# A change to a kernel

A Trainium2 kernel in Tile for eight cores. Each change is traced through the code before it is run; then its result is given, and at the end why.

## The inputs

From the reference program:

~~~python
kernel_name = 'mk_sandwich_d1_jaxref_r4_893377'
~~~

The reference program's inputs, by name, type and shape, before any split over the cores:

~~~text
L0_attn_x: bfloat16 [16, 512, 256]
L0_attn_qkv_w: bfloat16 [256, 768]
L0_attn_qkv_b: bfloat16 [768]
L0_attn_rq_w: bfloat16 [256, 64]
L0_attn_rq_b: bfloat16 [64]
L0_attn_rkv_w: bfloat16 [256, 128]
L0_attn_rkv_b: bfloat16 [128]
L0_attn_rout_w: bfloat16 [64, 256]
L0_attn_rout_b: bfloat16 [256]
L0_attn_out_w: bfloat16 [256, 256]
L0_attn_out_b: bfloat16 [256]
L0_attn_gl_w: bfloat16 [16, 1]
L0_attn_gr_w: bfloat16 [16, 1]
L0_ffn_gate_w: bfloat16 [8, 256]
L0_ffn_w_gate: bfloat16 [8, 256, 352]
L0_ffn_w_up: bfloat16 [8, 256, 352]
L0_ffn_w_down: bfloat16 [8, 352, 256]
L0_ffn_sw_gate: bfloat16 [256, 704]
L0_ffn_sw_up: bfloat16 [256, 704]
L0_ffn_sw_down: bfloat16 [704, 256]
~~~

## The kernel

This version passes the check below.

~~~python
import concourse.bass as bass
from concourse.replica_groups import PhysicalAddress, get_dma_mask_from_physical, logical_to_physical_core_id
import concourse.tile as tile
from concourse import mybir
BF = mybir.dt.bfloat16
F32 = mybir.dt.float32
I32 = mybir.dt.int32
U32 = mybir.dt.uint32
U16 = mybir.dt.uint16
A = mybir.AluOpType
ACT = mybir.ActivationFunctionType
X = mybir.AxisListType.X
NT = 8
EPS = 1e-5
def input_shard_spec():
    return {"L0_attn_x": (("core_a", "core_b", "hbm"), None, None)}
def kernel(tc, ins, outs):
    nc = tc.nc
    V, S, G, T = nc.vector, nc.scalar, nc.gpsimd, nc.tensor
    sb = tc.sbuf_pool(name="sb", bufs=1)
    wk = tc.sbuf_pool(name="wk", bufs=2)
    ps_ = tc.psum_pool(name="ps", bufs=1)
    dr = tc.tile_pool(name="dram", bufs=1, space=bass.MemoryType.DRAM)
    with sb as sb, wk as wk, ps_ as psum, dr as dram:
        BANKS = {"A": 4, "L": 1, "V": 1, "M": 1, "N": 1}
        def bank(tag, dt=F32):
            return psum.tile([128, 512 if dt is F32 else 1024], dt, name="p" + tag, tag="p" + tag, bufs=BANKS[tag])
        turn = [0]
        def bankS(dt=F32):
            turn[0] += 1
            return bank("VLMN"[turn[0] % 4], dt)
        x = sb.tile([128, NT, 256], BF, name="x")
        xin = ins["L0_attn_x"].rearrange("b (t p) d -> p (b t) d", p=128)
        nc.sync.dma_start(out=x[:, 0:4], in_=xin[:, 0:4])
        attw = sb.tile([128, 3584], BF, name="attw", tag="hsw")
        wqkv = attw[:, 0:1536].rearrange("p (k f) -> p k f", k=2)
        nc.sync.dma_start(out=wqkv, in_=ins["L0_attn_qkv_w"].rearrange("(k p) f -> p k f", p=128))
        nc.sync.dma_start(out=x[:, 4:8], in_=xin[:, 4:8])
        wrq = sb.tile([128, 2, 64], BF, name="wrq")
        nc.sync.dma_start(out=wrq[:], in_=ins["L0_attn_rq_w"].rearrange("(k p) f -> p k f", p=128))
        wrkv = sb.tile([128, 2, 128], BF, name="wrkv")
        nc.sync.dma_start(out=wrkv[:], in_=ins["L0_attn_rkv_w"].rearrange("(k p) f -> p k f", p=128))
        brow = sb.tile([1, 768 + 64 + 128 + 256 + 32], BF, name="brow")
        O_RQ, O_RKV, O_OUT, O_GL, O_GR = 768, 832, 960, 1216, 1232
        nc.sync.dma_start(out=brow[:, 0:768], in_=ins["L0_attn_qkv_b"].rearrange("(o f) -> o f", o=1))
        nc.sync.dma_start(out=brow[:, O_RQ:O_RQ + 64], in_=ins["L0_attn_rq_b"].rearrange("(o f) -> o f", o=1))
        nc.sync.dma_start(out=brow[:, O_RKV:O_RKV + 128], in_=ins["L0_attn_rkv_b"].rearrange("(o f) -> o f", o=1))
        nc.sync.dma_start(out=brow[:, O_OUT:O_OUT + 256], in_=ins["L0_attn_out_b"].rearrange("(o f) -> o f", o=1))
        nc.sync.dma_start(out=brow[:, O_GL:O_GL + 16], in_=ins["L0_attn_gl_w"].rearrange("f o -> o f"))
        nc.sync.dma_start(out=brow[:, O_GR:O_GR + 16], in_=ins["L0_attn_gr_w"].rearrange("f o -> o f"))
        wro = sb.tile([128, 256], BF, name="wro")
        V.memset(wro[:], 0.0)
        for h in range(4):
            nc.sync.dma_start(out=wro[32 * h:32 * h + 16], in_=ins["L0_attn_rout_w"][16 * h:16 * h + 16, :])
        brr = attw[0:1, 2560:2816]
        nc.sync.dma_start(out=brr, in_=ins["L0_attn_rout_b"].rearrange("(o f) -> o f", o=1))
        wo = sb.tile([128, 2, 256], BF, name="wo")
        nc.sync.dma_start(out=wo[:], in_=ins["L0_attn_out_w"].rearrange("(k p) f -> p k f", p=128))
        gw = sb.tile([8, 256], BF, name="gw")
        nc.sync.dma_start(out=gw[:], in_=ins["L0_ffn_gate_w"][:, :])
        swg = sb.tile([128, 2, 704], BF, name="swg")
        swu = sb.tile([128, 2, 704], BF, name="swu")
        swd = sb.tile([128, 6, 256], BF, name="swd")
        weg = sb.tile([128, 8, 2, 352], BF, name="weg")
        weu = sb.tile([128, 8, 2, 352], BF, name="weu")
        wed = sb.tile([128, 8, 3, 256], BF, name="wed")
        def load_ffn():
            nc.sync.dma_start(out=swg[:], in_=ins["L0_ffn_sw_gate"].rearrange("(k p) f -> p k f", p=128))
            nc.sync.dma_start(out=swu[:], in_=ins["L0_ffn_sw_up"].rearrange("(k p) f -> p k f", p=128))
            nc.sync.dma_start(out=swd[:, 0:5], in_=ins["L0_ffn_sw_down"][0:640].rearrange("(k p) f -> p k f", p=128))
            nc.sync.dma_start(out=swd[0:64, 5], in_=ins["L0_ffn_sw_down"][640:704])
            nc.sync.dma_start(out=weg[:].rearrange("p e k f -> p (e k) f"), in_=ins["L0_ffn_w_gate"].rearrange("e (k p) f -> p (e k) f", p=128))
            nc.sync.dma_start(out=weu[:].rearrange("p e k f -> p (e k) f"), in_=ins["L0_ffn_w_up"].rearrange("e (k p) f -> p (e k) f", p=128))
            for j in range(2):
                nc.sync.dma_start(out=wed[:, :, j], in_=ins["L0_ffn_w_down"][:, 128 * j:128 * j + 128].rearrange("e p f -> p e f"))
            nc.sync.dma_start(out=wed[32:128, :, 2], in_=ins["L0_ffn_w_down"][:, 256:352].rearrange("e p f -> p e f"))
        xbuf = dram.tile([8192, 260], U16, name="xbuf")
        zrow = sb.tile([128, 260], U16, name="zrow")
        V.memset(zrow[:], 0)
        nc.sync.dma_start(out=xbuf[:].rearrange("(p r) c -> p r c", p=128), in_=zrow[:].unsqueeze(1).to_broadcast([128, 64, 260]))
        load_ffn()
        G.memset(wed[0:32, :, 2], 0.0)
        ones = sb.tile([128, 128], BF, name="ones")
        V.memset(ones[:], 1.0)
        onesf = sb.tile([128, 8], F32, name="onesf")
        V.memset(onesf[:], 1.0)
        ident = sb.tile([128, 128], BF, name="ident")
        G.affine_select(ident[:], ones[:, 0:128], pattern=[[1, 128]], compare_op=A.is_equal, fill=0.0, base=0, channel_multiplier=-1)
        zf = sb.tile([128, 16], BF, name="zf")
        V.memset(zf[:], 0.0)
        lmask = sb.tile([128, 16], BF, name="lmask")
        G.affine_select(lmask[:], zf[:], pattern=[[-8, 16]], compare_op=A.is_ge, fill=-1e30, base=-8, channel_multiplier=1)
        warm = wk.tile([1, 1], F32, name="warm")
        S.activation(warm[:], onesf[0:1, 0:1], ACT.Exp)
        onec = sb.tile([128, 1], F32, name="onec")
        V.memset(onec[:], 1.0)
        z0 = sb.tile([128, 1], F32, name="z0")
        G.affine_select(z0[:], onec[:], pattern=[[0, 1]], compare_op=A.is_equal, fill=0.0, base=0, channel_multiplier=1)
        z8 = sb.tile([128, 1], F32, name="z8")
        G.affine_select(z8[:], onec[:], pattern=[[0, 1]], compare_op=A.is_ge, fill=0.0, base=-8, channel_multiplier=1)
        pc = sb.tile([128, 16], BF, name="pc")
        V.memset(pc[:], 0.125)
        poolm = sb.tile([128, 16], BF, name="poolm")
        G.affine_select(poolm[:], pc[:], pattern=[[-8, 16]], compare_op=A.is_ge, fill=0.0, base=0, channel_multiplier=1)
        G.affine_select(poolm[:], poolm[:], pattern=[[8, 16]], compare_op=A.is_ge, fill=0.0, base=7, channel_multiplier=-1)
        mhalf = sb.tile([128, 8], F32, name="mhalf")
        V.memset(mhalf[:], -0.5)
        mv1 = sb.tile([128, NT, 2], F32, name="mv1")
        rs1 = sb.tile([128, NT], F32, name="rs1")
        xn = sb.tile([128, NT, 256], BF, name="xn", tag="xnm")
        def rstd(out, var):
            n = var.shape[-1]
            tmp = wk.tile([128, 8], F32, name="lnv", bufs=4)
            G.tensor_scalar(tmp[:, 0:n], var, EPS, None, A.add)
            return G.tensor_tensor(out, tmp[:, 0:n], mhalf[:, 0:n], A.pow)
        def ln1(b):
            for t in range(4 * b, 4 * b + 4):
                st = wk.tile([128, 6], F32, name="st", bufs=4)
                V.bn_stats(st[:], x[:, t])
                V.bn_aggr(mv1[:, t], st[:])
            rstd(rs1[:, 4 * b:4 * b + 4], mv1[:, 4 * b:4 * b + 4, 1])
            for t in range(4 * b, 4 * b + 4):
                V.tensor_scalar(xn[:, t], x[:, t], mv1[:, t, 0:1], rs1[:, t:t + 1], A.subtract, A.mult)
        ln1(0)
        wkp = attw[:, 1536:2560].rearrange("p (k e f) -> p k e f", k=2, e=2)
        V.memset(wkp, 0.0)
        bpad = wk.tile([1, 3, 256], BF, name="bpad", tag="k2c", bufs=1)
        V.memset(bpad[:], 0.0)
        V.tensor_copy(bpad[:, 0], brow[:, 0:256])
        for e in range(2):
            eng = (V, G)[e]
            for k in range(2):
                eng.tensor_copy(wkp[:, k, e].rearrange("p (h e d) -> p h e d", e=2, d=16)[:, :, e], wqkv[:, k, 256:512].rearrange("p (h e d) -> p h e d", e=2, d=16)[:, :, e])
            V.tensor_copy(bpad[:, 1 + e].rearrange("p (h e d) -> p h e d", e=2, d=16)[:, :, e], brow[:, 256:512].rearrange("p (h e d) -> p h e d", e=2, d=16)[:, :, e])
        pb = bankS()
        for j in range(6):
            T.matmul(pb[:, j:j + 1], lhsT=bpad[:].rearrange("p a f -> p (a f)")[:, j * 128:(j + 1) * 128], rhs=ones[0:1, 0:1], start=True, stop=True)
        bqk = sb.tile([128, 6], F32, name="bqk")
        V.tensor_copy(bqk[:], pb[:, 0:6])
        wrqp = sb.tile([128, 2, 4, 32], BF, name="wrqp")
        wrkp = sb.tile([128, 2, 4, 32], BF, name="wrkp")
        brp = sb.tile([1, 3, 4, 32], BF, name="brp")
        G.memset(wrqp[:], 0.0)
        G.memset(wrkp[:], 0.0)
        V.memset(brp[:], 0.0)
        wrvp = sb.tile([128, 2, 4, 32], BF, name="wrvp")
        G.memset(wrvp[:], 0.0)
        G.tensor_copy(wrvp[:, :, :, 0:16], wrkv[:, :, 64:128].rearrange("p k (h d) -> p k h d", d=16))
        G.tensor_copy(wrqp[:, :, :, 0:16], wrq[:].rearrange("p k (h d) -> p k h d", d=16))
        G.tensor_copy(wrkp[:, :, :, 0:16], wrkv[:, :, 0:64].rearrange("p k (h d) -> p k h d", d=16))
        V.tensor_copy(brp[:, 0, :, 0:16], brow[:, O_RQ:O_RQ + 64].rearrange("p (h d) -> p h d", d=16))
        V.tensor_copy(brp[:, 1, :, 0:16], brow[:, O_RKV:O_RKV + 64].rearrange("p (h d) -> p h d", d=16))
        V.tensor_copy(brp[:, 2, :, 0:16], brow[:, O_RKV + 64:O_RKV + 128].rearrange("p (h d) -> p h d", d=16))
        pb = bankS()
        for j in range(3):
            T.matmul(pb[:, j:j + 1], lhsT=brp[:, j].rearrange("p h d -> p (h d)"), rhs=ones[0:1, 0:1], start=True, stop=True)
        brqk = sb.tile([128, 3], F32, name="brqk")
        V.tensor_copy(brqk[:], pb[:, 0:3])
        xnT = sb.tile([128, 2, 1024], BF, name="xnT")
        qT = sb.tile([128, 2, 1024], BF, name="qT", tag="qy")
        kT = sb.tile([128, 2, 2, 1024], BF, name="kT", tag="ky")
        vx = sb.tile([128, NT, 16, 18], BF, name="vx")
        V.memset(vx[:, :, :, 17:18], 1.0)
        rqT = sb.tile([128, 1024], BF, name="rqT")
        poolT = sb.tile([128, 2, 128], BF, name="poolT")
        rkbd = sb.tile([128, 2, 4, 64], BF, name="rkbd")
        G.memset(rkbd[:], 0.0)
        rvbd = sb.tile([128, 2, 4, 64], BF, name="rvbd")
        G.memset(rvbd[:], 0.0)
        rvo = sb.tile([128, 2, 2, 272], BF, name="rvo")
        def own(b, dt=F32):
            return bank("A", dt) if b else bankS(dt)
        def stage_a(b):
            bs = slice(512 * b, 512 * b + 512)
            pt = own(b, BF)
            pp = own(b)
            for k in range(2):
                if k:
                    pt = own(b, BF)
                for i in range(4):
                    t = 4 * b + i
                    T.transpose(pt[:, i * 128:(i + 1) * 128], xn[:, t, k * 128:(k + 1) * 128], ident[:])
                    T.matmul(pp[:, k * 64 + i * 16:k * 64 + i * 16 + 16], lhsT=xn[:, t, k * 128:(k + 1) * 128], rhs=poolm[:], start=True, stop=True)
                S.copy(xnT[:, k, bs], pt[:, 0:512])
            V.tensor_copy(poolT[:, :, b * 64:(b + 1) * 64], pp[:, 0:128].rearrange("p (k l) -> p k l", k=2))
            for j in range(6):
                w, g = divmod(j, 2)
                pq = own(b)
                for k in range(2):
                    lw = wqkv[:, k, g * 128:(g + 1) * 128] if w == 0 else wkp[:, k, w - 1, g * 128:(g + 1) * 128]
                    T.matmul(pq[:], lhsT=lw, rhs=xnT[:, k, bs], start=(k == 0), stop=(k == 1))
                bias = bqk[:, j:j + 1]
                if w == 0:
                    S.activation(qT[:, g, bs], pq[:], ACT.Identity, bias=bias)
                else:
                    V.tensor_scalar(kT[:, w - 1, g, bs], pq[:], bias, None, A.add)
        def stage_v(b):
            bs = slice(512 * b, 512 * b + 512)
            for i in range(4):
                t = 4 * b + i
                pv = own(b)
                for k in range(2):
                    T.matmul(pv[:, 0:272], lhsT=xnT[:, k, t * 128:(t + 1) * 128], rhs=wve[:, k].rearrange("p h d -> p (h d)"), start=(k == 0), stop=False)
                T.matmul(pv[:, 0:272], lhsT=ones[:, 0:128], rhs=bvr[:], start=False, stop=True)
                S.copy(vx[:, t, :, 0:17], pv[:, 0:272].rearrange("p (h d) -> p h d", d=17))
            pr = own(b)
            for k in range(2):
                T.matmul(pr[:], lhsT=wrqp[:, k].rearrange("p h d -> p (h d)"), rhs=xnT[:, k, bs], start=(k == 0), stop=(k == 1))
            V.tensor_scalar(rqT[:, bs], pr[:], brqk[:, 0:1], None, A.add)
            pr = own(b)
            for k in range(2):
                T.matmul(pr[:, 0:64], lhsT=wrkp[:, k].rearrange("p h d -> p (h d)"), rhs=poolT[:, k, b * 64:(b + 1) * 64], start=(k == 0), stop=(k == 1))
            for h in range(4):
                V.tensor_scalar(rkbd[32 * h:32 * h + 32, b, h], pr[32 * h:32 * h + 32, 0:64], brqk[32 * h:32 * h + 32, 1:2], None, A.add)
            pr = own(b)
            for k in range(2):
                T.matmul(pr[:, 0:64], lhsT=wrvp[:, k].rearrange("p h d -> p (h d)"), rhs=poolT[:, k, b * 64:(b + 1) * 64], start=(k == 0), stop=(k == 1))
            for h in range(4):
                V.tensor_scalar(rvbd[32 * h:32 * h + 32, b, h], pr[32 * h:32 * h + 32, 0:64], brqk[32 * h:32 * h + 32, 2:3], None, A.add)
            for j in range(2):
                pr = own(b)
                T.matmul(pr[:, 0:272], lhsT=rvbd[:, b, 2 * j:2 * j + 2].rearrange("p h l -> p (h l)"), rhs=wroe[:].rearrange("p h d -> p (h d)"), start=True, stop=True)
                S.copy(rvo[:, b, j], pr[:, 0:272])
        stage_a(0)
        ln1(1)
        pb = bankS()
        T.matmul(pb[:, 0:32], lhsT=ones[0:1, 0:128], rhs=brow[:, O_GL:O_GL + 32], start=True, stop=True)
        glr = sb.tile([128, 32], F32, name="glr")
        V.tensor_copy(glr[:], pb[:, 0:32])
        def ext(dst, src, n, off):
            sv = src.rearrange("p (h d) -> p h d", d=16)
            tmp = wk.tile([128, 16, 16], F32, name="exttmp", tag="k2b", bufs=2)
            V.tensor_tensor(tmp[0:n], sv, glr[0:n, off:off + 16].unsqueeze(1).to_broadcast([n, 16, 16]), A.mult)
            red = wk.tile([128, 16], F32, name="extred")
            V.tensor_reduce(red[0:n], tmp[0:n], X, A.add)
            V.tensor_copy(dst[:, :, 16], red[0:n])
            V.tensor_copy(dst[:, :, 0:16], sv)
        wve = sb.tile([128, 2, 16, 17], BF, name="wve")
        for k in range(2):
            ext(wve[:, k], wqkv[:, k, 512:768], 128, 0)
        bve = attw[0:1, 2816:3088].rearrange("p (h d) -> p h d", d=17)
        ext(bve, brow[:, 512:768], 1, 0)
        wroe = sb.tile([128, 16, 17], BF, name="wroe")
        ext(wroe[:], wro[:], 128, 16)
        bre = attw[0:1, 3088:3360].rearrange("p (h d) -> p h d", d=17)
        ext(bre, brr, 1, 16)
        def spread(row, name):
            n = row.shape[-1]
            pb = bankS()
            T.matmul(pb[:, 0:n], lhsT=ones[0:1, 0:128], rhs=row, start=True, stop=True)
            r = sb.tile([128, n], BF, name=name)
            S.activation(r[:], pb[:, 0:n], ACT.Copy, scale=1.0 / 128)
            return r
        bvr = spread(attw[0:1, 2816:3088], "bvr")
        brer = spread(attw[0:1, 3088:3360], "brer")
        bor = spread(brow[:, O_OUT:O_OUT + 256], "bor")
        sums = sb.tile([128, NT, 16, 2], F32, name="sums")
        x2 = sb.tile([128, NT, 256], F32, name="x2")
        c1 = sb.tile([128, NT], F32, name="c1")
        xn2T = sb.tile([128, 2, 1024], BF, name="xn2T")
        xlg = sb.tile([128, NT, 8], F32, name="xlg")
        lgs = sb.tile([128, NT, 8], F32, name="lgs")
        rs2 = sb.tile([128, NT], F32, name="rs2")
        xrow = sb.tile([128, NT, 2, 260], U16, name="xrow")
        PT = sb.tile([128, 4, 16, 256], BF, name="PT", tag="big32")
        amask = sb.tile([128, 2, 256], BF, name="amask")
        V.memset(amask[:], 0.0)
        G.affine_select(amask[:, :, 0:128], amask[:, :, 0:128], pattern=[[0, 2], [1, 128]], compare_op=A.is_gt, fill=-3.0e38, base=0, channel_multiplier=-1)
        G.affine_select(amask[:, :, 128:256], amask[:, :, 128:256], pattern=[[0, 2], [-1, 128]], compare_op=A.is_ge, fill=-3.0e38, base=0, channel_multiplier=1)
        V.memset(amask[0:1, :, 128:129], -3.0e38)
        lm2 = sb.tile([128, 2, 4, 32], BF, name="lm2")
        V.memset(lm2[:], 0.0)
        V.memset(lm2[:, 0, :, 16:32], -1e30)
        V.tensor_copy(lm2[:, 0, :, 0:16], lmask[:].unsqueeze(1).to_broadcast([128, 4, 16]))
        V.tensor_copy(lm2[:, 1, :, 16:32], lmask[:].unsqueeze(1).to_broadcast([128, 4, 16]))
        pnz = sb.tile([128, 2, 8, 64], BF, name="pnz")
        G.memset(pnz[:], 0.0)
        def latent(p):
            b, i0 = p // 2, 2 * (p % 2)
            nl = 16 * (i0 + 2)
            ps = bank("L")
            psa = ps[:, 0:8 * nl].rearrange("p (a h l) -> p a h l", a=2, h=4)
            psv = ps[:, 0:8 * nl].rearrange("p (a l) -> p a l", a=8)
            for a in range(2):
                t = 2 * p + a
                T.matmul(psa[:, a], lhsT=rqT[:, t * 128:(t + 1) * 128], rhs=rkbd[:, b, :, 0:nl], start=(a == 0), stop=False)
            T.matmul(psv[:, :, nl - 32:nl], lhsT=ident[:], rhs=lm2[:].rearrange("p a h l -> p (a h) l"), start=False, stop=True)
            mx = wk.tile([128, 8], F32, name="lmx")
            V.tensor_reduce(mx[:], psv, X, A.max)
            dl = wk.tile([128, 8, 64], F32, name="ldl", tag="k2a", bufs=1)
            V.tensor_tensor(dl[:, :, 0:nl], psv, mx[:].unsqueeze(2).to_broadcast([128, 8, nl]), A.subtract)
            pl = wk.tile([128, 8, 64], BF, name="lp", tag="a1", bufs=2)
            S.activation(pl[:, :, 0:nl], dl[:, :, 0:nl], ACT.Exp, scale=0.25)
            sm = wk.tile([128, 8], F32, name="lsm")
            V.tensor_reduce(sm[:], pl[:, :, 0:nl], X, A.add)
            V.reciprocal(sm[:], sm[:])
            if i0 == 0:
                V.tensor_scalar(sm[:, 0:4], sm[:, 0:4], z8[:], None, A.mult)
                pn = pnz[:, b]
            else:
                pn = wk.tile([128, 8, 64], BF, name="lpn", tag="a2", bufs=2)[:]
            V.tensor_tensor(pn[:, :, 0:nl], pl[:, :, 0:nl], sm[:].unsqueeze(2).to_broadcast([128, 8, nl]), A.mult)
            pt = bank("L", BF)
            for j in range(4):
                T.transpose(pt[:, j * 128:(j + 1) * 128], pn[:, 2 * j:2 * j + 2].rearrange("p h l -> p (h l)"), ident[:])
            pT = wk.tile([128, 4, 128], BF, name="lpT", tag="a3", bufs=2)
            S.copy(pT[:].rearrange("p a q -> p (a q)"), pt[:, 0:512])
            rem = wk.tile([128, 2, 16, 16], F32, name="rem", bufs=4)
            rz = wk.tile([128, 2, 16], F32, name="rz", bufs=4)
            for a in range(2):
                pr = bank("L")
                for j in range(2):
                    T.matmul(pr[:, 0:272], lhsT=pT[:, 2 * a + j], rhs=rvo[:, b, j], start=(j == 0), stop=False)
                T.matmul(pr[:, 0:272], lhsT=ones[:, 0:128], rhs=brer[:], start=False, stop=True)
                prv = pr[:, 0:272].rearrange("p (h d) -> p h d", d=17)
                S.copy(rem[:, a], prv[:, :, 0:16])
                V.tensor_copy(rz[:, a], prv[:, :, 16])
            pt = bank("L", BF)
            for a in range(2):
                for k in range(2):
                    T.transpose(pt[:, (2 * a + k) * 128:(2 * a + k + 1) * 128], x[:, 2 * p + a, k * 128:(k + 1) * 128], ident[:])
            xT = wk.tile([128, 4, 128], BF, name="xT", bufs=1)
            S.copy(xT[:].rearrange("p a q -> p (a q)"), pt[:, 0:512])
            pl = bank("L")
            for a in range(2):
                for k in range(2):
                    T.matmul(pl[:, a * 16:a * 16 + 16], lhsT=xT[:, 2 * a + k], rhs=gwhl[:, k], start=(k == 0), stop=(k == 1))
            V.tensor_reduce(xlg[:, 2 * p:2 * p + 2], pl[:, 0:32].rearrange("p (a c e) -> p a e c", c=2, e=8), X, A.add)
            return rem, rz
        def scores(t):
            b, i = divmod(t, 4)
            w = 256 if i < 3 else 128
            for g in range(2):
                for sp in range(2):
                    onpe = True
                    pair = [bank("A")[:].rearrange("p (s q) -> p s q", s=2)[:, :, 0:w] for _ in range(2)]
                    if onpe:
                        for psv in pair:
                            T.matmul(psv, lhsT=ident[:], rhs=amask[:, :, 0:w], start=True, stop=False)
                    for e in range(2):
                        for si, psv in enumerate(pair):
                            r0 = 32 * (2 * sp + si)
                            T.matmul(psv[:, e], lhsT=kT[r0:r0 + 32, e, g, t * 128:(t + 1) * 128], rhs=qT[r0:r0 + 32, g, t * 128:t * 128 + w], start=not onpe, stop=e == 1 or not onpe)
                    h0 = 8 * g + 4 * sp
                    for si, psv in enumerate(pair):
                        S.activation(PT[:, t % 4, h0 + 2 * si:h0 + 2 * si + 2, 0:w], psv, ACT.Exp, scale=0.25)
                    d = PT[:, t % 4, h0:h0 + 4, 0:w]
                    if not onpe:
                        G.affine_select(d[:, :, 0:128], d[:, :, 0:128], pattern=[[0, 4], [1, 128]], compare_op=A.is_gt, fill=0.0, base=0, channel_multiplier=-1)
                        if w == 256:
                            G.affine_select(d[:, :, 128:256], d[:, :, 128:256], pattern=[[0, 4], [-1, 128]], compare_op=A.is_ge, fill=0.0, base=0, channel_multiplier=1)
                            G.memset(d[0:1, :, 128:129], 0.0)
        def evac(t, pv, lv):
            pvv = pv[:, 0:288].rearrange("p (h d) -> p h d", d=18)
            S.copy(lv, pvv[:, :, 0:16])
            S.copy(sums[:, t], pvv[:, :, 16:18])
            if t % 4 == 0:
                G.tensor_scalar(sums[:, t, :, 1], sums[:, t, :, 1], z0[:], None, A.add)
        def local_pv(t, lv):
            b, i = divmod(t, 4)
            pv = bank("V")
            for h in range(16):
                o = pv[:, h * 18:(h + 1) * 18]
                s = h
                if i > 0:
                    T.matmul(o, lhsT=PT[:, (t - 1) % 4, s, 128:256], rhs=vx[:, t - 1, h], start=True, stop=False)
                T.matmul(o, lhsT=PT[:, t % 4, s, 0:128], rhs=vx[:, t, h], start=(i == 0), stop=True)
            evac(t, pv, lv)
        def mix(p, lv, rem_):
            tt = slice(2 * p, 2 * p + 2)
            rem, rz = rem_
            r = wk.tile([128, 2, 16], F32, name="r")
            V.reciprocal(r[:], sums[:, tt, :, 1])
            z = wk.tile([128, 2, 16], F32, name="z")
            V.tensor_tensor(z[:], sums[:, tt, :, 0], r[:], A.mult)
            V.tensor_tensor(z[:], z[:], rz[:], A.add)
            e = wk.tile([128, 2, 16], F32, name="e")
            S.activation(e[:], z[:], ACT.Exp, scale=-1.0)
            gt = wk.tile([128, 2, 16], F32, name="gt")
            V.tensor_scalar(gt[:], e[:], 1.0, None, A.add)
            V.reciprocal(gt[:], gt[:])
            og = wk.tile([128, 2, 16], F32, name="og")
            V.tensor_scalar(og[:], gt[:], -1.0, 1.0, A.mult, A.add)
            V.tensor_tensor(r[:], r[:], gt[:], A.mult)
            t1 = wk.tile([128, 2, 16, 16], BF, name="t1", tag="a4", bufs=2)
            V.tensor_tensor(t1[:], lv[:], r[:].unsqueeze(3).to_broadcast([128, 2, 16, 16]), A.mult)
            t2 = wk.tile([128, 2, 16, 16], BF, name="t2", tag="a5", bufs=2)
            (V if p == 3 else G).tensor_tensor(t2[:], rem[:], og[:].unsqueeze(3).to_broadcast([128, 2, 16, 16]), A.mult)
            mx = wk.tile([128, 512], BF, name="mixed", tag="a6", bufs=2)
            V.tensor_tensor(mx[:], t1[:].rearrange("p a h d -> p (a h d)"), t2[:].rearrange("p a h d -> p (a h d)"), A.add)
            pt = bank("M", BF)
            for k in range(4):
                T.transpose(pt[:, k * 128:(k + 1) * 128], mx[:, k * 128:(k + 1) * 128], ident[:])
            mT = wk.tile([128, 4, 128], BF, name="mT", tag="a7", bufs=2)
            S.copy(mT[:].rearrange("p a q -> p (a q)"), pt[:, 0:512])
            pa = bank("M")
            for a in range(2):
                o = pa[:, a * 256:(a + 1) * 256]
                for k in range(2):
                    T.matmul(o, lhsT=mT[:, 2 * a + k], rhs=wo[:, k], start=(k == 0), stop=False)
                T.matmul(o, lhsT=ones[:, 0:128], rhs=bor[:], start=False, stop=True)
            pl = bank("N")
            for a in range(2):
                o = pl[:, a * 16:(a + 1) * 16]
                for k in range(2):
                    T.matmul(o, lhsT=mT[:, 2 * a + k], rhs=wghl[:, k].rearrange("p c e -> p (c e)"), start=(k == 0), stop=False)
                T.matmul(o, lhsT=ones[:, 0:128], rhs=wghl[:, 2].rearrange("p c e -> p (c e)"), start=False, stop=True)
            al = wk.tile([128, 2, 8], F32, name="al", bufs=3)
            V.tensor_reduce(al[:], pl[:, 0:32].rearrange("p (a c e) -> p a e c", c=2, e=8), X, A.add)
            return pa, al
        last_pow = [None]
        def stats(src, rs):
            st = wk.tile([128, 2, 6], F32, name="st2")
            mv = wk.tile([128, 2, 2], F32, name="mv2", bufs=6)
            for a in range(2):
                V.bn_stats(st[:, a], src(a))
                V.bn_aggr(mv[:, a], st[:, a])
            last_pow[0] = rstd(rs, mv[:, :, 1])
            return mv
        def norms(p, pa):
            pa, al = pa
            t0 = 2 * p
            rs = wk.tile([128, 2], F32, name="rs1a", bufs=3)
            mv = stats(lambda a: pa[:, a * 256:(a + 1) * 256], rs[:])
            for a in range(2):
                V.scalar_tensor_tensor(x2[:, t0 + a], pa[:, a * 256:(a + 1) * 256], rs[:, a:a + 1], x[:, t0 + a], A.mult, A.add)
            for a in range(2):
                V.scalar_tensor_tensor(lgs[:, t0 + a], al[:, a], rs[:, a:a + 1], xlg[:, t0 + a], A.mult, A.add)
            G.tensor_tensor(c1[:, t0:t0 + 2], mv[:, :, 0], rs[:], A.mult)
            mv = stats(lambda a: x2[:, t0 + a], rs2[:, t0:t0 + 2])
            for a in range(2):
                V.tensor_scalar(xrow[:, t0 + a, 0, 0:256].bitcast(BF), x2[:, t0 + a], mv[:, a, 0:1], rs2[:, t0 + a:t0 + a + 1], A.subtract, A.mult)
                V.tensor_copy(xrow[:, t0 + a, 1, 0:256], xrow[:, t0 + a, 0, 0:256])
            pf = bank("N", BF)
            for a in range(2):
                for k in range(2):
                    o = (2 * k + a) * 128
                    T.transpose(pf[:, o:o + 128], xrow[:, t0 + a, 0, k * 128:(k + 1) * 128].bitcast(BF), ident[:])
            S.copy(xn2T[:, :, p * 256:(p + 1) * 256], pf[:, 0:512].rearrange("p (a q) -> p a q", a=2))
        NB = 23
        iota8 = sb.tile([128, 8], F32, name="iota8")
        G.iota(iota8[:], pattern=[[1, 8]], base=0, channel_multiplier=0, allow_small_or_imprecise_dtypes=True)
        e1024 = sb.tile([128, 8], F32, name="e1024")
        G.iota(e1024[:], pattern=[[1024, 8]], base=0, channel_multiplier=0, allow_small_or_imprecise_dtypes=True)
        thr = sb.tile([128, 8, 8], F32, name="thr")
        G.iota(thr[:], pattern=[[0, 8], [128, 8]], base=0, channel_multiplier=0, allow_small_or_imprecise_dtypes=True)
        bio = sb.tile([128, NB], F32, name="bio")
        G.iota(bio[:], pattern=[[1, NB]], base=0, channel_multiplier=0, allow_small_or_imprecise_dtypes=True)
        prow = sb.tile([128, 1], F32, name="prow")
        G.iota(prow[:], pattern=[[0, 1]], base=0, channel_multiplier=1, allow_small_or_imprecise_dtypes=True)
        for t in range(NT):
            for c in range(2):
                G.iota(xrow[:, t, c, 256:258].bitcast(U32), pattern=[[0, 1]], base=1024 * c + 128 * t, channel_multiplier=1)
        ustr = sb.tile([128, 128], BF, name="ustr")
        G.affine_select(ustr[:], ones[:, 0:128], pattern=[[1, 128]], compare_op=A.is_gt, fill=0.0, base=0, channel_multiplier=-1)
        M = sb.tile([128, NT, 8], BF, name="M")
        pos = sb.tile([128, NT, 2], U32, name="pos")
        ybuf = dram.tile([2048, 256], BF, name="ybuf")
        scat = []
        def route(ts):
            n = len(ts)
            t0 = ts[0]
            tt = slice(t0, t0 + n)
            m8 = wk.tile([128, n, 8], F32, name="m8")
            i8 = wk.tile([128, n, 8], U32, name="i8")
            for j in range(n):
                V.max(m8[:, j], lgs[:, t0 + j])
                V.max_index(i8[:, j], m8[:, j], lgs[:, t0 + j])
            i8f = wk.tile([128, n, 2], F32, name="i8f")
            V.tensor_copy(i8f[:], i8[:, :, 0:2])
            M1 = wk.tile([128, n, 8], F32, name="M1")
            M2 = wk.tile([128, n, 8], F32, name="M2")
            ib = iota8[:].unsqueeze(1).to_broadcast([128, n, 8])
            V.tensor_tensor(M1[:], ib, i8f[:, :, 0:1].to_broadcast([128, n, 8]), A.is_equal)
            V.tensor_tensor(M2[:], ib, i8f[:, :, 1:2].to_broadcast([128, n, 8]), A.is_equal)
            V.tensor_tensor(M[:, tt], M1[:], M2[:], A.add)
            pr = bank("N")
            for j, t in enumerate(ts):
                o = pr[:, j * 8:j * 8 + 8]
                for u in range(t):
                    T.matmul(o, lhsT=ones[:, 0:128], rhs=M[:, u], start=(u == 0), stop=False)
                T.matmul(o, lhsT=ustr[:], rhs=M[:, t], start=(t == 0), stop=True)
            R = wk.tile([128, n, 8], F32, name="R")
            V.tensor_tensor(R[:], pr[:, 0:8 * n].rearrange("p (t e) -> p t e", e=8), e1024[:].unsqueeze(1).to_broadcast([128, n, 8]), A.add)
            V.tensor_tensor(M1[:], M1[:], R[:], A.mult)
            V.tensor_tensor(M2[:], M2[:], R[:], A.mult)
            pf_ = wk.tile([128, n, 2], F32, name="posf")
            V.tensor_reduce(pf_[:, :, 0], M1[:], X, A.add)
            V.tensor_reduce(pf_[:, :, 1], M2[:], X, A.add)
            V.tensor_copy(pos[:, tt], pf_[:])
            ex = wk.tile([128, n, 8], F32, name="ex")
            V.tensor_tensor(ex[:], m8[:], m8[:, :, 0:1].to_broadcast([128, n, 8]), A.subtract)
            V.tensor_tensor(ex[:], ex[:], rs2[:, tt].unsqueeze(2).to_broadcast([128, n, 8]), A.mult)
            S.activation(ex[:], ex[:], ACT.Exp)
            zz = wk.tile([128, n], F32, name="zz")
            V.tensor_reduce(zz[:], ex[:], X, A.add)
            den = wk.tile([128, n], F32, name="den")
            V.tensor_tensor(den[:], ex[:, :, 0], ex[:, :, 1], A.add)
            V.scalar_tensor_tensor(den[:], zz[:], 1e-20, den[:], A.mult, A.add)
            V.reciprocal(den[:], den[:])
            for c in range(2):
                V.scalar_tensor_tensor(xrow[:, tt, c, 258:260].bitcast(F32).rearrange("p t o -> p (t o)"), ex[:, :, c], 2.5, den[:], A.mult, A.mult)
        def dispatch(t):
            for c in range(2):
                ins_ = G.indirect_dma_start(out=xbuf[:], out_offset=bass.IndirectOffsetOnAxis(ap=pos[:, t, c:c + 1], axis=0), in_=xrow[:, t, c], in_offset=None, bounds_check=8191, oob_is_err=False)
                for o in scat:
                    tc.declare_no_dep(ins_.ins, o.ins, reason="rows of different assignments are different rows")
                scat.append(ins_)
        def slow_attention():
            mask2 = wk.tile([128, 2, 256], BF, name="mask2", bufs=1)
            V.memset(mask2[:], 0.0)
            G.affine_select(mask2[:, :, 0:128], mask2[:, :, 0:128], pattern=[[0, 2], [1, 128]], compare_op=A.is_ge, fill=-3.0e38, base=0, channel_multiplier=-1)
            V.memset(mask2[:, :, 0:1], -3.0e38)
            G.affine_select(mask2[:, :, 128:256], mask2[:, :, 128:256], pattern=[[0, 2], [-1, 128]], compare_op=A.is_gt, fill=-3.0e38, base=0, channel_multiplier=1)
            for t in range(NT):
                b, i = divmod(t, 4)
                p, a = divmod(t, 2)
                if a == 0:
                    lv = wk.tile([128, 2, 16, 16], F32, name="lv", bufs=2)
                w = 256 if i else 128
                lo = 0 if i else 128
                pv = bank("V")
                for hp in range(8):
                    g, s = divmod(hp, 4)
                    rows = slice(32 * s, 32 * s + 32)
                    ps = bank("A")[:].rearrange("p (e k) -> p e k", e=2)[:, :, 0:w]
                    for e in range(2):
                        T.matmul(ps[:, e], lhsT=qT[rows, g, t * 128:(t + 1) * 128], rhs=kT[rows, e, g, (t + 1) * 128 - w:(t + 1) * 128], start=(e == 0), stop=False)
                    T.matmul(ps, lhsT=ident[:], rhs=mask2[:, :, lo:256], start=False, stop=True)
                    mx = wk.tile([128, 2], F32, name="smx")
                    V.tensor_reduce(mx[:], ps, X, A.max)
                    G.tensor_scalar(mx[:], mx[:], -0.25, None, A.mult)
                    pe = wk.tile([128, 2, 256], BF, name="spe", tag="a6", bufs=2)
                    for e in range(2):
                        S.activation(pe[:, e, 0:w], ps[:, e], ACT.Exp, scale=0.25, bias=mx[:, e:e + 1])
                    if i == 0:
                        G.memset(pe[0:1, :, 0:w], 0.0)
                    pt = bank("M", BF)
                    n = w // 128
                    for e in range(2):
                        for j in range(n):
                            T.transpose(pt[:, (n * e + j) * 128:(n * e + j + 1) * 128], pe[:, e, j * 128:(j + 1) * 128], ident[:])
                    pT = wk.tile([128, 4, 128], BF, name="spT", tag="a7", bufs=2)
                    S.copy(pT[:, 0:2 * n].rearrange("p a q -> p (a q)"), pt[:, 0:2 * n * 128])
                    for e in range(2):
                        h = 2 * hp + e
                        for j in range(n):
                            T.matmul(pv[:, h * 18:(h + 1) * 18], lhsT=pT[:, n * e + j], rhs=vx[:, t - n + 1 + j, h], start=(j == 0), stop=(j == n - 1))
                evac(t, pv, lv[:, a])
                if a:
                    norms(p, mix(p, lv, latent(p)))
                    route([2 * p, 2 * p + 1])
                    dispatch(2 * p)
                    dispatch(2 * p + 1)
        def guard():
            mxs = wk.tile([128, 2], F32, name="mxs")
            V.tensor_reduce(mxs[:, 0:1], sums[:, :, :, 1], mybir.AxisListType.XY, A.max)
            V.tensor_reduce(mxs[:, 1:2], sums[:, :, :, 1], mybir.AxisListType.XY, A.min)
            bad = wk.tile([128, 2], F32, name="bad")
            V.tensor_scalar(bad[:, 0:1], mxs[:, 0:1], 1e30, None, A.is_gt)
            V.tensor_scalar(bad[:, 1:2], mxs[:, 1:2], 1e-30, None, A.is_lt)
            badb = wk.tile([128, 1], BF, name="badb")
            V.tensor_tensor(badb[:], bad[:, 0:1], bad[:, 1:2], A.add)
            pb = bank("L")
            T.matmul(pb[0:1, 0:1], lhsT=badb[:], rhs=ones[:, 0:1], start=True, stop=True)
            badi = sb.tile([1, 1], I32, name="badi")
            V.tensor_copy(badi[:], pb[0:1, 0:1])
            flag = nc.values_load(badi[0:1, 0:1], min_val=0, max_val=256)
            return flag
        stage_v(0)
        gm = wk.tile([8, 1], F32, name="gm", bufs=1)
        V.tensor_reduce(gm[:], gw[:], X, A.add)
        V.tensor_scalar(gm[:], gm[:], 1.0 / 256, None, A.mult)
        gwc = wk.tile([8, 256], F32, name="gwc", tag="k2b", bufs=2)
        V.tensor_scalar(gwc[:], gw[:], gm[:], None, A.subtract)
        g2 = wk.tile([8, 2, 256], BF, name="g2", tag="a4", bufs=2)
        V.tensor_copy(g2[:, 0], gwc[:])
        V.tensor_tensor(g2[:, 1], gwc[:], g2[:, 0], A.subtract)
        pbt = bankS(BF)
        for k in range(2):
            for c in range(2):
                o = (2 * k + c) * 8
                T.transpose(pbt[:, o:o + 8], g2[:, c, k * 128:(k + 1) * 128], ident[0:8, 0:8])
        gwhl = sb.tile([128, 2, 16], BF, name="gwhl")
        V.tensor_copy(gwhl[:].rearrange("p k e -> p (k e)"), pbt[:, 0:32])
        pbt = bankS(BF)
        for k in range(2):
            for j in range(3):
                src = wo[:, j, k * 128:(k + 1) * 128] if j < 2 else bor[:, k * 128:(k + 1) * 128]
                T.transpose(pbt[:, (3 * k + j) * 128:(3 * k + j + 1) * 128], src, ident[:])
        woT = wk.tile([128, 2, 3, 128], BF, name="woT", tag="k2b", bufs=2)
        S.copy(woT[:].rearrange("p k j q -> p (k j q)"), pbt[:, 0:768])
        pb = bankS()
        for j in range(3):
            for k in range(2):
                T.matmul(pb[:, j * 16:(j + 1) * 16], lhsT=woT[:, k, j], rhs=gwhl[:, k], start=(k == 0), stop=(k == 1))
        wgf = wk.tile([128, 3, 8], F32, name="wgf", bufs=1)
        V.tensor_reduce(wgf[:], pb[:, 0:48].rearrange("p (j c e) -> p j e c", c=2, e=8), X, A.add)
        wghl = sb.tile([128, 3, 2, 8], BF, name="wghl")
        V.tensor_copy(wghl[:, :, 0], wgf[:])
        V.tensor_tensor(wghl[:, :, 1], wgf[:], wghl[:, :, 0], A.subtract)
        rem, lvs, attn = {}, {}, {}
        rem[0] = latent(0)
        rem[1] = latent(1)
        scores(0)
        scores(1)
        stage_a(1)
        stage_v(1)
        lvs[0] = wk.tile([128, 2, 16, 16], F32, name="lv", bufs=2)
        local_pv(0, lvs[0][:, 0])
        local_pv(1, lvs[0][:, 1])
        attn[0] = mix(0, lvs.pop(0), rem.pop(0))
        rem[2] = latent(2)
        rem[3] = latent(3)
        scores(2)
        scores(3)
        norms(0, attn.pop(0))
        route([0, 1])
        lvs[1] = wk.tile([128, 2, 16, 16], F32, name="lv", bufs=2)
        local_pv(2, lvs[1][:, 0])
        local_pv(3, lvs[1][:, 1])
        attn[1] = mix(1, lvs.pop(1), rem.pop(1))
        scores(4)
        scores(5)
        norms(1, attn.pop(1))
        with tc.issue_after(last_pow[0].ins):
            dispatch(0)
            dispatch(1)
        route([2, 3])
        lvs[2] = wk.tile([128, 2, 16, 16], F32, name="lv", bufs=2)
        local_pv(4, lvs[2][:, 0])
        local_pv(5, lvs[2][:, 1])
        scores(6)
        scores(7)
        attn[2] = mix(2, lvs.pop(2), rem.pop(2))
        lvs[3] = wk.tile([128, 2, 16, 16], F32, name="lv", bufs=2)
        local_pv(6, lvs[3][:, 0])
        local_pv(7, lvs[3][:, 1])
        flag = guard()
        norms(2, attn.pop(2))
        with tc.issue_after(last_pow[0].ins):
            dispatch(2)
            dispatch(3)
        attn[3] = mix(3, lvs.pop(3), rem.pop(3))
        route([4, 5])
        norms(3, attn.pop(3))
        with tc.issue_after(last_pow[0].ins):
            dispatch(4)
            dispatch(5)
        route([6, 7])
        dispatch(6)
        dispatch(7)
        cnt = sb.tile([128, 8], F32, name="cnt")
        oob = sb.tile([128, NB], F32, name="oob")
        tab = sb.tile([1, 2, 24], I32, name="tab")
        ysh = sb.tile([128, NT, 256], BF, name="ysh")
        hs = sb.tile([128, 6, 512], BF, name="hs", tag="hsw")
        def table():
            pc_ = bank("L")
            for t in range(NT):
                T.matmul(pc_[:, 0:8], lhsT=ones[:, 0:128], rhs=M[:, t], start=(t == 0), stop=(t == NT - 1))
            V.tensor_copy(cnt[:], pc_[:, 0:8])
            g8 = wk.tile([128, 8, 8], F32, name="g8")
            V.tensor_tensor(g8[:], cnt[:].unsqueeze(2).to_broadcast([128, 8, 8]), thr[:], A.is_gt)
            nbk = wk.tile([128, 8], F32, name="nbk")
            V.tensor_reduce(nbk[:], g8[:], X, A.add)
            inc = wk.tile([128, 8], F32, name="inc")
            V.tensor_tensor_scan(inc[:], onesf[:, 0:8], nbk[:], 0.0, A.mult, A.add)
            ge = wk.tile([128, NB, 8], F32, name="ge", bufs=1)
            V.tensor_tensor(ge[:], bio[:].unsqueeze(2).to_broadcast([128, NB, 8]), inc[:].unsqueeze(1).to_broadcast([128, NB, 8]), A.is_ge)
            eb = wk.tile([128, NB], F32, name="eb")
            V.tensor_reduce(eb[:], ge[:], X, A.add)
            V.tensor_tensor(ge[:], ge[:], nbk[:].unsqueeze(1).to_broadcast([128, NB, 8]), A.mult)
            jb = wk.tile([128, NB], F32, name="jb")
            V.tensor_reduce(jb[:], ge[:], X, A.add)
            V.tensor_tensor(jb[:], bio[:], jb[:], A.subtract)
            V.tensor_tensor(ge[:], iota8[:].unsqueeze(1).to_broadcast([128, NB, 8]), eb[:].unsqueeze(2).to_broadcast([128, NB, 8]), A.is_equal)
            V.tensor_tensor(ge[:], ge[:], cnt[:].unsqueeze(1).to_broadcast([128, NB, 8]), A.mult)
            nr = wk.tile([128, NB], F32, name="nr")
            V.tensor_reduce(nr[:], ge[:], X, A.add)
            V.scalar_tensor_tensor(nr[:], jb[:], -128.0, nr[:], A.mult, A.add)
            V.tensor_scalar(oob[:], nr[:], prow[:], 1.0e6, A.is_le, A.mult)
            V.memset(tab[:], 0)
            V.tensor_scalar(eb[:], eb[:], 7.0, None, A.min)
            V.tensor_scalar(jb[:], jb[:], 7.0, 128.0, A.min, A.mult)
            V.tensor_copy(tab[:, 0, 0:NB], eb[0:1])
            V.scalar_tensor_tensor(tab[:, 1, 0:NB], eb[0:1], 1024.0, jb[0:1], A.mult, A.add)
        def shared(b, exp_tables):
            bs = slice(512 * b, 512 * b + 512)
            for f in range(6):
                n = min(128, 704 - f * 128)
                pg, pu = bank("A"), bank("A")
                for w, pp in ((swg, pg), (swu, pu)):
                    for k in range(2):
                        T.matmul(pp[0:n], lhsT=w[:, k, f * 128:f * 128 + n], rhs=xn2T[:, k, bs], start=(k == 0), stop=(k == 1))
                sg = wk.tile([128, 512], BF, name="sg", tag="a1", bufs=2)
                if exp_tables:
                    S.activation(sg[0:n], pg[0:n], ACT.Tanh, scale=0.5)
                    V.scalar_tensor_tensor(sg[0:n], sg[0:n], 1.0, pg[0:n], A.add, A.mult)
                    su = wk.tile([128, 512], BF, name="su", tag="a2", bufs=2)
                    S.copy(su[0:n], pu[0:n])
                    V.tensor_tensor(hs[0:n, f], sg[0:n], su[0:n], A.mult)
                else:
                    S.activation(sg[0:n], pg[0:n], ACT.Silu)
                    V.tensor_tensor(hs[0:n, f], sg[0:n], pu[0:n], A.mult)
            for i in range(4):
                t = 4 * b + i
                po = bank("N" if i % 2 else "M")
                for f in range(6):
                    n = min(128, 704 - f * 128)
                    T.matmul(po[:, 0:256], lhsT=hs[0:n, f, i * 128:(i + 1) * 128], rhs=swd[0:n, f], start=(f == 0), stop=(f == 5))
                S.activation(ysh[:, t], po[:, 0:256], ACT.Copy, scale=0.5 if exp_tables else 1.0)
        table()
        shared(0, True)
        with tc.If(flag > 0, preferred_fallthrough_block=False):
            slow_attention()
            table()
            shared(0, True)
        _, rv = nc.values_load_multi_w_load_instructions(tab[0:1, 1, 0:NB], engines=[mybir.EngineType.SP], min_val=0, max_val=8064, skip_runtime_bounds_check_because="expert <= 7 and block <= 7 are clamped when the table is built")
        shared(1, False)
        _, ev = nc.values_load_multi_w_load_instructions(tab[0:1, 0, 0:NB], engines=[mybir.EngineType.PE], min_val=0, max_val=7, skip_runtime_bounds_check_because="clamped to 0..7 when the table is built")
        yscat = []
        xgr = sb.tile([128, 15, 260], U16, name="xgr", tag="ky")
        st_x, st_h, st_y = {}, {}, {}
        warm2 = sb.tile([1, 1], F32, name="warm2")
        def blk_x(blk):
            xg = xgr[:, blk % 15]
            nc.sync.dma_start(out=xg, in_=xbuf[bass.ds(rv[blk], 128), :])
            di = wk.tile([128, 1], U32, name="di", bufs=6)
            V.tensor_tensor(di[:], xg[:, 256:258].bitcast(U32), oob[:, blk:blk + 1], A.max)
            pt = bank("L", BF)
            for k in range(2):
                T.transpose(pt[:, k * 128:(k + 1) * 128], xg[:, k * 128:(k + 1) * 128].bitcast(BF), ident[:])
            xgT = wk.tile([128, 2, 128], BF, name="xgT", bufs=4)
            V.tensor_copy(xgT[:].rearrange("p a q -> p (a q)"), pt[:, 0:256])
            st_x[blk] = (xg, di, xgT)
        def blk_g(blk):
            e, xgT = ev[blk], st_x[blk][2]
            pg, pu = bank("A"), bank("A")
            for w, pp in ((weg, pg), (weu, pu)):
                for k in range(2):
                    T.matmul(pp[:, 0:352], lhsT=xgT[:, k], rhs=w[:, bass.ds(e, 1), k, :].rearrange("p a f -> p (a f)"), start=(k == 0), stop=(k == 1))
            sg = wk.tile([128, 352], BF, name="sge", tag="a2", bufs=2)
            S.activation(sg[:], pg[:, 0:352], ACT.Silu)
            hh = wk.tile([128, 352], BF, name="hh", tag="a3", bufs=2)
            V.tensor_tensor(hh[:], sg[:], pu[:, 0:352], A.mult)
            st_h[blk] = hh
        def blk_h(blk):
            hh = st_h[blk]
            ph = bank("M", BF)
            for f in range(3):
                fo = (0, 128, 224)[f]
                T.transpose(ph[:, f * 128:(f + 1) * 128], hh[:, fo:fo + 128], ident[:])
            hT = wk.tile([128, 3, 128], BF, name="hT", tag="a4", bufs=2)
            S.copy(hT[:].rearrange("p f q -> p (f q)"), ph[:, 0:384])
            st_h[blk] = hT
        def blk_d(blk):
            e, hT = ev[blk], st_h.pop(blk)
            xg, di, _ = st_x.pop(blk)
            po = bank("N" if blk % 2 else "V")
            for f in range(3):
                T.matmul(po[:, 0:256], lhsT=hT[:, f], rhs=wed[:, bass.ds(e, 1), f, :].rearrange("p a f -> p (a f)"), start=(f == 0), stop=(f == 2))
            yo = wk.tile([128, 256], BF, name="yo", bufs=4)
            st_y[0] = yo
            S.activation(yo[:], po[:, 0:256], ACT.Copy, scale=xg[:, 258:260].bitcast(F32))
            ins_ = G.indirect_dma_start(out=ybuf[:], out_offset=bass.IndirectOffsetOnAxis(ap=di[:], axis=0), in_=yo[:], in_offset=None, bounds_check=2047, oob_is_err=False)
            for o in yscat:
                tc.declare_no_dep(ins_.ins, o.ins, reason="rows of different assignments are different rows")
            yscat.append(ins_)
        with tc.manual_schedule(engines={mybir.EngineType.PE}):
            blk_x(0)
            blk_x(1)
            for i in range(NB + 2):
                if i < NB:
                    blk_g(i)
                if 0 <= i - 1 < NB:
                    blk_h(i - 1)
                if i + 2 < NB:
                    blk_x(i + 2)
                if 0 <= i - 2 < NB:
                    blk_d(i - 2)
        mine = sb.tile([128, NT, 256], BF, name="mine", tag="xnm")
        every = sb.tile([128, NT, 7, 256], BF, name="every", tag="big32")
        y2 = sb.tile([128, NT, 2, 256], BF, name="y2", tag="ky")
        of = outs[0].rearrange("b s d -> (b s) d")
        ofr = of.rearrange("(r t p) d -> t p r d", r=8, t=NT)
        yin = ybuf[:].rearrange("(c t p) d -> t p c d", c=2, t=NT)
        epsc = sb.tile([128, 1], F32, name="epsc")
        V.memset(epsc[:], EPS)
        S.activation(warm2[:], st_y[0][0:1, 0:1], ACT.Sqrt, scale=0.0)
        def finish(t):
            nc.sync.dma_start(out=y2[:, t], in_=yin[t])
            py = bank("A")
            for j, part in enumerate((ysh[:, t], y2[:, t, 0], y2[:, t, 1])):
                T.matmul(py[:, 0:256], lhsT=ident[:], rhs=part, start=(j == 0), stop=(j == 2))
            st = wk.tile([128, 6], F32, name="st3", bufs=4)
            mv = wk.tile([128, 2], F32, name="mv3", bufs=4)
            V.bn_stats(st[:], py[:, 0:256])
            V.bn_aggr(mv[:], st[:])
            rs = wk.tile([128, 1], F32, name="rs3", bufs=4)
            S.activation(rs[:], mv[:, 1:2], ACT.Sqrt, bias=epsc[:])
            V.reciprocal(rs[:], rs[:])
            nb = wk.tile([128, 1], F32, name="nb3", bufs=4)
            V.tensor_tensor(nb[:], mv[:, 0:1], rs[:], A.mult)
            V.scalar_tensor_tensor(nb[:], nb[:], -1.0, c1[:, t:t + 1], A.mult, A.subtract)
            yf = wk.tile([128, 256], F32, name="yf", tag="k2b", bufs=2)
            S.activation(yf[:], py[:, 0:256], ACT.Identity, bias=nb[:], scale=rs[:])
            V.tensor_tensor(mine[:, t], yf[:], x2[:, t], A.add)
        with tc.collective(replica_groups=[list(range(8))], shared_outs=[every[:]], sems=NT, alternate_barrier_sems=True) as cc:
            for q in range(NT):
                finish(q)
            for arm in tc.SwitchCoreId([mybir.EngineType.Pool, mybir.EngineType.SP], n=256):
                rank = arm.logical % 8
                phys = [logical_to_physical_core_id(arm.logical - rank + r, arm.node_id_4) for r in range(8)]
                mask = [get_dma_mask_from_physical(p, phys[0]) for p in phys]
                to = PhysicalAddress.from_phys(phys[0])
                if rank == 0:
                    cc.wait_entry_barrier(synchronizes=[])
                for q in range(NT):
                    if rank:
                        cc.remote_dma(every[:, q, rank - 1], mine[:, q], remote_sem=cc.sems[q], pid=to.pnc, routing_id=to.rid, dma_engine_mask=mask[rank])
                    else:
                        cc.wait_inc(cc.sems[q], sum(m.bit_count() for m in mask[1:]), acquire=[every[:, q]])
                        last = nc.sync.dma_start(out=ofr[q, :, 1:8], in_=every[:, q])
                if rank == 0:
                    with tc.issue_after(last.ins):
                        nc.sync.dma_start(out=of[0:1024, :].rearrange("(t p) d -> p t d", p=128), in_=mine[:])
~~~

## The check

Each version is built for the chip and then run in the instruction-level simulator with its race detector on. The run must end, and the outputs must be finite and agree with the reference within bounds. A version can fail by a data race, a semaphore race, a deadlock, NaN or inf, wrong values, a read of memory that it has not written, or a refusal by the build. The simulator fills memory that was never written with NaN and refuses most reads of bytes that still belong to an earlier tile. Tile gives a tile its slot at its first write; tiles of one tag take their slots in the order in which the code first writes them, while other ready work may be reordered; a deadlock over slots is found when the kernel is built.

## Change 1, to the kernel above

~~~diff
--- before.py
+++ after.py
@@ -385,7 +385,7 @@
             t1 = wk.tile([128, 2, 16, 16], BF, name="t1", tag="a4", bufs=2)
             V.tensor_tensor(t1[:], lv[:], r[:].unsqueeze(3).to_broadcast([128, 2, 16, 16]), A.mult)
             t2 = wk.tile([128, 2, 16, 16], BF, name="t2", tag="a5", bufs=2)
-            (V if p == 3 else G).tensor_tensor(t2[:], rem[:], og[:].unsqueeze(3).to_broadcast([128, 2, 16, 16]), A.mult)
+            V.tensor_tensor(t2[:], rem[:], og[:].unsqueeze(3).to_broadcast([128, 2, 16, 16]), A.mult)
             mx = wk.tile([128, 512], BF, name="mixed", tag="a6", bufs=2)
             V.tensor_tensor(mx[:], t1[:].rearrange("p a h d -> p (a h d)"), t2[:].rearrange("p a h d -> p (a h d)"), A.add)
             pt = bank("M", BF)
@@ -611,11 +611,11 @@
         local_pv(1, lvs[0][:, 1])
         attn[0] = mix(0, lvs.pop(0), rem.pop(0))
         rem[2] = latent(2)
-        rem[3] = latent(3)
         scores(2)
         scores(3)
         norms(0, attn.pop(0))
         route([0, 1])
+        rem[3] = latent(3)
         lvs[1] = wk.tile([128, 2, 16, 16], F32, name="lv", bufs=2)
         local_pv(2, lvs[1][:, 0])
         local_pv(3, lvs[1][:, 1])
@@ -636,17 +636,17 @@
         lvs[3] = wk.tile([128, 2, 16, 16], F32, name="lv", bufs=2)
         local_pv(6, lvs[3][:, 0])
         local_pv(7, lvs[3][:, 1])
-        flag = guard()
         norms(2, attn.pop(2))
         with tc.issue_after(last_pow[0].ins):
             dispatch(2)
             dispatch(3)
         attn[3] = mix(3, lvs.pop(3), rem.pop(3))
-        route([4, 5])
         norms(3, attn.pop(3))
         with tc.issue_after(last_pow[0].ins):
             dispatch(4)
             dispatch(5)
+        flag = guard()
+        route([4, 5])
         route([6, 7])
         dispatch(6)
         dispatch(7)
~~~

### Trace

1. The hunks in order.
 - `mix`: the `t2` multiply for p = 0, 1, 2 moves from GpSimd to VectorE. It reads `rem` and `og` and writes tag a5.
 - `rem[3] = latent(3)` moves from before `scores(2)` to after `route([0, 1])`. It touches PSUM tag pL, wk tags a1, a2, a3, k2a, `rem`, `rz`, `xT`, and `xlg[:, 6:8]`.
 - `flag = guard()` moves from before `norms(2, ...)` to after `dispatch(5)`. It uses one pL bank, `mxs`, `bad`, `badb`, `badi`.
 - `route([4, 5])` moves from before `norms(3, ...)` to after `dispatch(4)` and `dispatch(5)`. It touches `pos[:, 4:6]`, `M[:, 4:6]`, `xrow[:, 4:6, c, 258:260]` and bank pN.

2. Is the `t2` operand set legal on VectorE? `rem[:]` is [128, 2, 16, 16] F32 in SBUF, `og` is broadcast to that shape, and the output is BF16 in SBUF. All start at partition 0, so the two inputs share a quadrant. The unmodified line already takes this form at p = 3. The slot a5 has 2 buffers and is read by the following `V.tensor_tensor(mx[:], ...)`. Legal.

3. Does the later `latent(3)` upset slots or readers? `rem` and `rz` have bufs=4, so pairs 0 to 3 each own a slot. The consumer `mix(3, ..., rem.pop(3))` comes far later. `xlg[:, 6:8]` is read by `norms(3)`, also later. For p = 3, b is 1 and `rvo[:, 1]`, `rkbd[:, 1]`, `rqT` were written by `stage_v(1)`, which precedes both positions. Bank pL is taken and freed inside `latent` in code order, and nothing held across the move needs a pL bank or tags a1 to a3. This move closes on those lines.

4. Does `guard()` still see complete data? It reads `sums[:, :, :, 1]`; the last writer is `evac` within `local_pv(7, ...)`, earlier in both versions. `flag` is first used in `with tc.If(flag > 0, ...)`, after the new place. Its pL bank is released after `V.tensor_copy(badi[:], pb[0:1, 0:1])`. No fault.

5. Who writes the bytes that `dispatch(4)` reads? It issues `G.indirect_dma_start(out=xbuf[:], out_offset=...(ap=pos[:, t, c:c + 1], ...), in_=xrow[:, t, c], ...)` for c = 0, 1. The only writer of `pos` is `V.tensor_copy(pos[:, tt], pf_[:])` inside `route`.
 - First trip: `route([0, 1])` comes before `dispatch(0)` and `dispatch(1)`, so `pos[:, 0:2]` is there.
 - Middle trip: `route([2, 3])` comes before `dispatch(2)` and `dispatch(3)`.
 - Now t = 4, 5: the code reads norms(2), dispatch(2), dispatch(3), mix(3), norms(3), dispatch(4), dispatch(5), guard, route([4, 5]). No `route` covering 4 or 5 precedes.
 - Last trip: `route([6, 7])` then `dispatch(6)`, `dispatch(7)`, intact.

6. Could scheduling place `route([4, 5])` first anyway? Dependencies follow the traced order: the read in `dispatch(4)` precedes the write in `route`, which makes a write-after-read edge, so the write waits for the read. `issue_after` only puts the scatters behind the last pow on GpSimd. Nothing supplies the data earlier, and `pos` has no memset. The tile holds its slot from `route([0, 1])`, yet the bytes of columns 4 and 5 have never been written.

7. What about the payload? `xrow[:, 4, c, 0:256]` comes from `norms(2)` and 256:258 from the iota, both written. The gate words 258:260 come only from the last line of `route`, so these four bytes per row are unwritten too. Both index and source of four scatters are bad.

8. Does `bounds_check=8191, oob_is_err=False` rescue it? At most, a garbage index above 8191 drops the rows. Then tokens 512 to 767 never reach `xbuf`, while `table()` still counts them through `M`. Zero rows would be fetched and `ybuf` rows 512:768 and 1536:1792 would go unwritten, then be read by `finish(4)` and `finish(5)`. So NaN would be read there if the first read went unnoticed. The slow branch would dispatch again, but it runs only if `flag > 0`.

9. Ranking: the read of `pos[:, 4]` in `dispatch(4)` before any write is certain on every schedule and comes first; NaN from the unwritten `ybuf` rows is a downstream form of the same fault. The other hunks hold. The forecast is a failure on a read of never-written memory.

Verdict before the run: it reads memory that it has not written, or goes out of bounds (chance of passing: 3 in 100).

### Result

The version read memory that it had not written, or went out of bounds.

~~~text
concourse.bass_interp.WorkerFailure: Worker process crashed during simulation: 1 (exit code 1), 2 (exit code 1), 3 (exit code 1), 4 (exit code 1), 5 (exit code 1), 6 (exit code 1), 7 (exit code 1), 8 (exit code 1)
Worker 1 raised RuntimeError: Attempt to read data for sbuf tensor pos_419 (id: 97) accessed memory that's uninitialized
(The other workers' errors are in this exception's `raised`, and on stderr.)
~~~

## Trying a fix

Step 5 found this fault: the message's `pos_419` is the tile `pos`, whose columns 4 and 5 `dispatch(4)` and `dispatch(5)` read before the moved `route([4, 5])` writes them. Step 7's gate words share that writer, so `route([4, 5])` must precede both dispatches.

~~~diff
--- before.py
+++ after.py
@@ -643,9 +643,9 @@
         attn[3] = mix(3, lvs.pop(3), rem.pop(3))
         norms(3, attn.pop(3))
+        route([4, 5])
         with tc.issue_after(last_pow[0].ins):
             dispatch(4)
             dispatch(5)
         flag = guard()
-        route([4, 5])
         route([6, 7])
         dispatch(6)
~~~

`route([4, 5])` now writes `pos[:, 4:6]` and the gate words before both dispatches, while it stays later than `norms(3)` and `guard()` stays late. Its inputs come from `norms(2)`. The one pN bank is free again after the copy in `norms(3)`, and `route` has no pow, so `last_pow` is unchanged. No slot count grows. The remaining risk is a hidden fault in the other moves, which looks small. Chance of passing: 93 in 100.

The patched version passed the check.

The run confirms that `route([4, 5])` traced before both dispatches cures the fault, in the simulator only, as the patched version was not run on a chip. The try's "Its inputs come from `norms(2)`" is incomplete: the matmuls also read `M[:, 0:4]`, from earlier `route` calls. It gives up `route([4, 5])` after `dispatch(5)` and `guard()`; before `norms(3, ...)` is another place. No hunk was tested alone.

## Why change 1 failed

The rule, from the check's own text, is that memory may not be read before it is written. Before the change, the traced order protected these columns: `route([4, 5])` stood ahead of `dispatch(4)` and `dispatch(5)`. On a chip the failing version would be wrong as well (not run): the scatters would use whatever SBUF held as offsets, with rows dropped above `bounds_check=8191` or laid in wrong places, while `table()` still counts those tokens through `M`.

The trace in hindsight. The forecast was right. Step 5 decided it by naming the single writer and listing the order up to `route([4, 5])`; step 6 showed that scheduling cannot reverse it. Recounted: two tiles by two values of `c` give four scatters; 258:260 in U16 is four bytes; rows 512:768 and 1536:1792 follow from `base=1024 * c + 128 * t`.

The printed error settles that on worker 1 the `pos` read is met first. Step 8's downstream NaN remains not run, since the simulation stopped earlier. The patched version keeps the VectorE `t2`, the later `latent(3)` and the later `guard()`, so its pass bears out steps 2, 3 and 4 together in the simulator, none of them alone.

To carry over. When a producing call such as `route` is moved past calls that read its output, as scatter offsets or as data, find for each column read a call that writes it and confirm that this call is traced earlier. Tile orders a later write behind the read and does not supply the missing data.
